# A change to a kernel

A Trainium2 kernel in raw Bass. Each change is traced through the code before it is run; then its result is given, and at the end why.

## The kernel

This version passes the check below. Parts that the changes do not touch are left out, as marked.

~~~python
from contextlib import ExitStack
import numpy as np
from concourse import mybir
F32 = mybir.dt.float32
F32R = mybir.dt.float32r
I32 = mybir.dt.int32
U32 = mybir.dt.uint32
ALU = mybir.AluOpType
ACT = mybir.ActivationFunctionType
AX_X = mybir.AxisListType.X
P = 128
EPS = 1e-5
# ... lines 13 to 38 left out
a_v.1 a_v.2 a_v.3 a_t.3 l_turn3 a_scores.0 l_route l_g.0 l_u.0 l_g.1 a_nT l_cT l_u.1 a_scores.1 l_c.0 l_g.2 a_mix.0
a_scores.2 l_c.1 a_mix.1 e_turn1 a_scores.3 l_u.2 l_g.3 a_mix.2 a_scores.4 l_c.2 l_u.3 l_g.4 a_mix.3 a_scores.5
l_c.3 l_u.4 a_mix.4 a_scores.6 l_down.0 l_down.1 a_mix.5 a_scores.7 l_down.2 a_mix.6 l_down.3 a_mix.7 a_out.0
a_out.1 l_x.0 l_x.1
# ... lines 43 to 45 left out
l_norm a_nexp l_turn3 e_stats l_route l_pick l_hg.0 l_coef l_hu.0 e_apply l_cT l_hg.1 a_nT l_hc.0 a_mix.0 l_hu.1
l_hc.1 a_mix.1 l_hg.2 e_scan l_hu.2 l_hg.3 a_mix.2 l_hu.3 l_hc.2 a_mix.3 l_hg.4 e_sum l_hc.3 l_hu.4 a_mix.4
l_dstats.0 a_mix.5 s_flo a_mix.6 l_dstats.1 l_end.0 a_mix.7 l_end.1 l_astats.0 a_o.0 l_aapply.0 l_astats.1 a_end.0
# ... lines 49 to 63 left out
a_m.0 a_m.1 a_null a_k.0 f_turn.0 f_turn.1 f_ce.0 f_ce.1 a_k.1 f_sw.0 f_me.0 a_kr.0 a_t.0 a_m.2 f_ceT f_sw.1 a_k.2
a_k.3 f_relu.0 f_sw.2 a_t.1 a_m.3 a_kr.1 f_relu.1 f_sw.3 a_kt f_ce2 a_v.0 l_turn2 f_ml.0 f_ml.1 a_t.2 a_v.1 f_me.1
f_ce2T a_t.3 a_v.2 f_ml.2 f_ml.3 a_v.3 f_out.0 l_turn3 f_out.1 l_route a_scores.0 l_g.0 f_out.2 f_out.3 a_nT
a_scores.1 l_u.0 l_g.1 a_mix.0 a_scores.2 a_mix.1 l_u.1 e_turn1 l_g.2 a_scores.3 a_mix.2 l_u.2 l_cT a_scores.4
a_mix.3 l_g.3 l_u.3 l_c.0 a_scores.5 l_g.4 a_mix.4 l_c.1 a_scores.6 l_c.2 a_mix.5 l_u.4 l_c.3 a_scores.7 a_mix.6
l_down.0 l_down.1 l_down.2 a_mix.7 l_down.3 a_out.0 a_out.1 l_x.0 l_x.1
# ... lines 70 to 72 left out
a_ss.2 f_hid.1 a_u.1 a_u.2 f_hid.2 a_ss.3 a_kss f_hid.3 f_ce2 l_turn2 a_u.3 f_ce2_apply l_res f_pick l_norm a_nexp
l_turn3 e_stats f_out.0 l_route l_pick f_out.1 l_hg.0 l_coef f_out.2 f_out.3 f_end_stats a_nT a_mix.0 l_hg.1 e_apply
l_hu.0 a_mix.1 l_hu.1 e_scan a_mix.2 l_cT l_hg.2 l_hu.2 a_mix.3 l_hg.3 l_hc.0 l_hu.3 a_mix.4 l_hc.1 l_hg.4 e_sum
l_hc.2 a_mix.5 l_hc.3 l_hu.4 f_end a_mix.6 l_dstats.0 a_mix.7 l_dstats.1 l_end.0 l_end.1 l_astats.0 a_o.0 l_astats.1
# ... lines 77 to 79 left out
a_m.0 a_m.1 f_turn.0 f_turn.1 a_k.0 a_k.1 f_me.0 f_sw.0 a_t.0 a_m.2 f_ceT f_sw.1 a_k.2 a_k.3 f_sw.2 a_t.1 a_m.3 a_ks
f_relu.0 f_relu.1 f_sw.3 f_pick a_v.0 a_t.2 f_ml.0 a_v.1 f_me.1 a_t.3 f_ce2T f_ml.1 a_v.2 f_ml.2 f_ml.3 l_turn3
# ... lines 82 to 85 left out
f_stats.0 f_stats.1 a_ss.0 f_ce a_ss.1 a_ss.2 f_ce_apply a_ss.3 a_kss.0.0 f_ce2 l_turn2 a_kss.0.1 l_res f_bias
# ... lines 87 to 92 left out
a_m.0 a_m.1 a_k.0 a_null f_turn.0 f_turn.1 a_k.1 f_ce.0 f_ce.1 f_sw.0 a_t.0 a_kr.0 a_m.2 f_sw.1 f_me.0 a_k.2 f_ceT
f_sw.2 f_relu.0 f_relu.1 a_k.3 f_sw.3 f_ce2 a_t.1 a_kr.1 a_m.3 a_kt a_v.0 f_ce2T l_turn2 f_ml.0 f_ml.1 a_t.2 f_me.1
f_ml.2 f_ml.3 a_v.1 a_t.3 f_out.0 a_v.2 f_out.1 l_turn3 f_out.2 a_v.3 l_route a_scores.0 l_g.0 f_out.3 a_nT
a_scores.1 l_g.1 l_u.0 a_mix.0 a_scores.2 l_u.1 l_cT a_mix.1 a_scores.3 l_g.2 l_c.0 a_mix.2 a_scores.4 l_u.2 l_c.1
l_g.3 a_mix.3 a_scores.5 l_u.3 l_c.2 a_mix.4 a_scores.6 l_c.3 l_g.4 l_u.4 a_mix.5 a_scores.7 a_mix.6 l_down.0
l_down.1 l_down.2 l_down.3 a_mix.7 a_out.0 a_out.1 l_x.0 l_x.1
# ... lines 99 to 101 left out
f_hid.1 a_ss.2 a_u.1 f_hid.2 a_u.2 f_ce2 f_hid.3 f_ce2_apply a_kss f_pick a_ss.3 l_turn2 a_u.3 l_res a_nexp l_norm
l_turn3 f_out.0 l_route f_out.1 l_pick f_out.2 l_hg.0 f_out.3 a_nT l_hu.0 l_coef a_mix.0 l_hg.1 a_mix.1 l_cT
f_end_stats l_hc.0 l_hu.1 l_hg.2 a_mix.2 l_hc.1 l_hu.2 a_mix.3 l_hg.3 l_hu.3 l_hc.2 a_mix.4 a_mix.5 l_hg.4 l_hu.4
l_hc.3 f_end a_mix.6 l_dstats.0 l_dstats.1 l_end.0 a_mix.7 l_end.1 l_astats.1 l_astats.0 a_o.0 l_aapply.1 l_aapply.0
# ... lines 106 to 108 left out
a_m.0 a_m.1 a_k.0 f_turn.0 f_turn.1 a_k.1 f_sw.0 a_t.0 a_m.2 f_sw.1 f_me.0 f_ceT f_sw.2 a_k.2 f_relu.0 f_relu.1
a_k.3 f_sw.3 f_pick a_t.1 a_ks a_m.3 a_v.0 f_ce2T f_ml.0 f_ml.1 a_t.2 f_me.1 f_ml.2 f_ml.3 a_v.1 a_t.3 a_nexp a_v.2
# ... lines 111 to 114 left out
f_stats.1 f_stats.0 a_ss.0 f_ce a_ss.1 a_keep f_ce_apply a_ss.2 f_ce2 a_kss.0.0 a_ss.3 l_turn2 a_kss.0.1 l_res
# ... lines 116 to 121 left out
a_m.0 a_m.1 a_null a_k.0 a_k.1 f_turn.0 f_turn.1 f_ce.0 f_ce.1 f_sw.0 a_t.0 a_m.2 a_k.2 f_sw.1 a_kr.0 f_me.0 f_ceT
f_sw.2 a_k.3 f_relu.0 f_relu.1 a_t.1 f_sw.3 a_m.3 a_v.0 a_kr.1 f_ce2 a_kt a_t.2 f_ml.0 a_v.1 f_me.1 a_t.3 f_ml.1
f_ce2T f_ml.2 a_v.2 f_ml.3 a_v.3 a_scores.0 a_nT f_out.0 f_out.1 a_scores.1 f_out.2 f_out.3 a_scores.2 a_mix.0
a_scores.3 a_mix.1 a_scores.4 a_mix.2 a_scores.5 a_mix.3 a_scores.6 a_mix.4 a_scores.7 a_mix.5 a_out.0 a_mix.6 a_mix.7
a_out.1 F_turn.0 F_ce.0
""",
    "DVE": """
f_stats.1 f_stats.0 a_ss.0 f_apply.0 f_apply.1 a_ss.1 f_turn.0 f_turn.1 a_u.0 f_ce f_hid.0 f_route a_null f_ce_apply
f_hid.1 a_ss.2 a_u.1 f_pick f_hid.2 a_u.2 f_hid.3 a_ss.3 f_ce2 a_kss a_u.3 f_ce2_apply a_nexp a_nT f_out.0 f_out.1
f_out.2 f_out.3 f_end_stats a_mix.0 a_mix.1 a_mix.2 f_end a_mix.3 a_mix.4 a_mix.5 a_o.0 a_mix.6 a_mix.7 a_end.0
F_stats.0 F_apply.0 a_o.1 F_turn.0 a_end.1
""",
    "ACT": """
a_m.0 a_m.1 a_k.0 f_turn.0 f_turn.1 a_k.1 f_sw.0 a_t.0 a_m.2 f_sw.1 f_pick f_me.0 f_ceT a_k.2 f_sw.2 a_k.3 a_t.1 f_relu.0
f_relu.1 f_sw.3 a_m.3 a_ks a_v.0 a_t.2 f_ml.0 a_v.1 a_t.3 f_ml.1 f_ce2T f_ml.2 f_me.1 a_v.2 f_ml.3 a_v.3
a_nexp a_scores.0 a_scores.1 a_scores.2 a_scores.3 a_scores.4 a_scores.5 a_scores.6 a_scores.7 F_turn.0
""",
    "POOL": """
f_stats.0 f_stats.1 a_ss.0 a_ss.1 f_ce a_keep f_ce_apply a_ss.2 f_bias a_ss.3 f_ce2 a_kss.0.0 a_kss.0.1 a_kss.1.0 a_kss.1.1
a_scores.0 a_scores.1 f_end_stats a_scores.2 a_scores.3 a_scores.4 a_scores.5 a_scores.6 a_scores.7 a_o.0
F_stats.0 a_o.1
""",
}
# ... lines 145 to 155 stand in the diff
""",
    "POOL": """
f_stats.1 f_ce f_ce_apply f_bias f_ce2 f_zstats.0 f_zstats.1
""",
}
class Signal:
    def __init__(self, sem, per):
        self.sem, self.per = sem, per
    def at(self, g, n=None):
        return g * self.per + (self.per if n is None else n)
class Norm:
    def __init__(self, sb, signal, name, more=0, twice=False):
        self.six = sb(name + "_six", [P, 4, 6])
        self.mv = sb(name + "_mv", [P, 4, 2])
        self.var = sb(name + "_var", [P, 4])
        self.rstd = sb(name + "_rstd", [P, 4])
        self.steps = signal(name + "_steps", 13 + more)
        self.rooted = signal(name + "_rooted", 1)
        self.scale, self.add = (1.0 + EPS, EPS * EPS) if twice else (1.0, EPS)
# ... lines 175 to 182 left out
        self.scale, self.add = (1.0 + EPS, EPS * EPS) if twice else (1.0, EPS)
def program(nc, a, out):
    x = a["L0_attn_x"]
    B, L, D = x.shape
    SEQ = 2
    G = B // SEQ
    T = SEQ * L // P
    N = T * P
    H, DH, NULLS = 16, 64, 2
# ... lines 192 to 195 left out
    J1 = I1 // P
# ... lines 197 to 203 left out
    U = 8
    QW = 4
    with ExitStack() as ctx:
        def sb(name, shape, dt=F32):
            return ctx.enter_context(nc.sbuf_tensor(name, shape, dt))
        def sem(name):
            return ctx.enter_context(nc.semaphore(name))
        def signal(name, per):
            return Signal(sem(name), per)
        bank = [ctx.enter_context(nc.psum_tensor(f"bank{i}", [P, 512], F32)) for i in range(8)]
# ... lines 214 to 247 left out
        w_out = sb("w_out", [P, H * DH // P, P])
        w_nk = Twin("w_nk", H * NULLS)
        w_nulls = sb("w_nulls", [P, P])
# ... lines 251 to 256 left out
        w_sw2 = sb("w_sw2", [P, J1, P])
        w_me = sb("w_me", [P, 2 * P])
        w_c2 = sb("w_c2", [P, 2, P])
# ... lines 260 to 263 left out
        w_ml2 = sb("w_ml2", [P, J1, P])
        b_me = sb("b_me", [P, 2])
        b_f1 = sb("b_f1", [P, 2])
        b_ml = sb("b_ml", [P, J1])
# ... lines 268 to 273 left out
        x1 = sb("x1", [P, T, D])
# ... lines 275 to 316 left out
        pick1 = sb("pick1", [P, 2, T, 8])
# ... lines 318 to 331 left out
        hid_sw = [mixed_flat[:, j, :] for j in range(4)]
        hid_me = [mixed_flat[:, 4 + j, :] for j in range(2)]
        hid_relu = [mixed_flat[:, 6 + j, :] for j in range(2)]
        def k_sumsq(g):
            return (k_square[1] if g else hid_me[0])[:, 0:T * H].rearrange("p (t h) -> p t h", h=H)
        null_rows, null_T = hid_relu[1], hid_sw[3]
        ml_early = [square[:, j, :] for j in range(4)]
        ml_last = [v.rearrange("p t d -> p (t d)") for v in (x1[:], xn[:], xin[:], w0_down[:, 0:4, :])]
        null_slots = null_p[:, :, :, 0:QW * NULLS].rearrange("p t i (q n) -> p t q i n", n=NULLS)
        den_rows, rec_cols = bank[7][:, 2 * P:4 * P], hid_sw[0][:, 2 * P:4 * P]
# ... lines 342 to 345 left out
        late_sum = [hid_sw[1 + i].rearrange("p (m j q) -> p m j q", m=2, q=P) for i in range(2)]
        ce_res = x4[:]
        w_f_raw = [v[:].rearrange("p t d -> p (t d)") for v in (x4m, x4, x3)]
        outT = qT
# ... lines 350 to 457 left out
        def use(g, kind, t=0, k=0):
# ... lines 459 to 493 left out
        a_s = signal("a_s", 6 * U)
        a_odd1 = signal("a_odd1", 2 * U)
        a_exp = signal("a_exp", 2 * H)
        a_mask = signal("a_mask", 2 * H)
        a_late = signal("a_late", U)
        a_nT = signal("a_nT", 1)
        a_nrows = signal("a_nrows", 2)
        a_tot = signal("a_tot", U)
        a_nshare = signal("a_nshare", SEQ)
        a_nn = signal("a_nn", 2)
        a_den = signal("a_den", U)
        a_pv = signal("a_pv", U)
        a_mix = signal("a_mix", 4 * U)
        a_out = signal("a_out", 2)
# ... lines 508 to 511 left out
        f_pick = signal("f_pick", 10 + 2 * T)
        f_coefd = signal("f_coefd", 1)
        f_gap = signal("f_gap", 1)
        f_gu = signal("f_gu", J1)
        f_tanh = signal("f_tanh", J1)
        f_hid = signal("f_hid", 2 * J1)
        f_me = signal("f_me", 2)
        f_meg = signal("f_meg", 2)
        f_ml = signal("f_ml", J1)
        f_mlg = signal("f_mlg", J1)
        f_ce = signal("f_ce", 4)
        f_ced = signal("f_ced", 3)
        f_res = signal("f_res", 2)
        f_cec = signal("f_cec", 2)
        f_r = signal("f_r", 2)
        f_relu = signal("f_relu", 2)
        f_gT = signal("f_gT", 1)
# ... lines 529 to 534 stand in the diff
            return bank[6 + b][:, 0:2 * (P + 8)].rearrange("p (t d) -> p t d", t=2)
        def seq_of(m):
            return m // 8
        def head_of(m, j):
            return 4 * (m // 2 % 4) + 2 * j + m % 2
        def unit_of(c):
            return divmod(c, U // SEQ)
        def k_round(i, k):
            return divmod(2 * i + k, 4)
        def k_pair(i, k):
            r, c = k_round(i, k)
            return 2 * c + r
        def units_ahead(text):
            steps_ahead = [s[0] for s in table(text)]
            return steps_ahead[:steps_ahead.index("e_turn1")].count("a_mix")
        fold_cols = bank[6][:, 0:P]
        def out_bank(g, h):
            return bank[7 if h else 5]
        def down_bank(g, h):
            return bank[(5 if first(g) else 6) if h else 4]
        def turn_bank(g, h):
            return bank[5 - h if ending(g) else 4 + h]
        def ending(g):
            return g == G - 1
        def sw_banks(g, j):
            return (bank[0], bank[1]) if ending(g) and j % 2 else (bank[4], bank[5])
        def me_bank(g, j):
            return bank[2 + j] if ending(g) else bank[7]
        def ml_bank(g, j):
            return bank[2 + j % 2] if ending(g) else bank[4 + j % 2]
        def mix_bank(g, t):
# ... lines 566 to 571 stand in the diff
            return x2[:].rearrange("p t d -> p (t d)") if g == 0 else hid_relu[0]
        def xm_full(g):
            return xin[:].rearrange("p t d -> p (t d)") if ending(g) else conv[:, 2, :]
        def tanh_f(g, j):
            return (kT[:, 0, :], conv[:, 0, :])[j % 2] if ending(g) else conv[:, 1, :]
        def mixed_out(g):
            return x1 if ending(g) else x4m
        def mix_terms(g):
# ... lines 580 to 585 stand in the diff
            return late_sum[c % 2]
        def tiles(h):
            return range(2 * h, 2 * h + 2)
        def half(h):
            return slice(2 * h * P, 2 * h * P + 2 * P)
        def rows3(ap):
            return ap.rearrange("p (t d) -> p t d", t=T)
        POOL_TIME, POOL_IDENT = 1, 4
        POOL_SEL = POOL_IDENT + 7
        POOL_SLOPE = POOL_SEL + 7 + H
        POOL_FILLED = POOL_SLOPE + 8
        ACT_MADE = 15
        block = ctx.enter_context(nc.Block())
        def play(steps, S, **group):
            for name, *rest in S:
                if name.lower() in steps:
# ... lines 602 to 610 left out
        def score_banks(g, c):
            return bank[4:7] if ending(g) and c and c % 2 == 0 else bank[0:3]
# ... lines 613 to 635 left out
        loads2 = [
# ... lines 637 to 650 left out
            *((w_out[32 * j:32 * j + 32, f::2, :], w_out_rows[j, :, :, f, :]) for j in range(QW) for f in range(2)),
        ]
        loads3 = [
# ... lines 654 to 662 left out
            (w_sw2[:], a["L1_ffn_sw_w2"].rearrange("(c p) d -> p c d", p=P)),
            (w_c2[:], a["L1_ffn_me_c2w"].rearrange("(c p) d -> p c d", p=P)),
            (w_f2[:], a["L1_ffn_ce_f2w"].rearrange("(c p) d -> p c d", p=P)),
            (w_f_raw[2], a["L1_ffn_ml_w1"]), (w_ml2[:], a["L1_ffn_ml_w2"].rearrange("(c p) d -> p c d", p=P)),
# ... lines 667 to 704 left out
        def _(pool):
# ... lines 706 to 758 left out
            def s_kvlo(h):
                cols = slice(h * H * DH, (h + 1) * H * DH)
# ... lines 761 to 810 left out
            def k_norms(g, b, part):
                pool.wait_ge(a_kss.sem, a_kss.at(g))
                ts = slice(2 * b, 2 * b + 2)
                hs = slice(H // 2 * part, H // 2 * (part + 1))
                pool.tensor_tensor(rnorm[:, 0, ts, hs], k_sumsq(g)[:, ts, hs], minus_half[:, hs].unsqueeze(1).to_broadcast([P, 2, H // 2]),
                                   ALU.pow).then_inc(a_kroot.sem, 1)
            def mask(g, c):
                for s in range(2):
                    h = 2 * c + s
                    pool.wait_ge(a_exp.sem, a_exp.at(g, 2 * h + 2))
# ... lines 821 to 827 left out
                elif first(g):
                    pool.wait_ge(all_set, 1)
                elif not ending(g):
                    pool.wait_ge(f_e.sem, f_e.at(g - 1))
# ... lines 832 to 839 left out
            def weigh_biases(g):
# ... lines 841 to 845 left out
                terms = mix_terms(g)
                mix_bias = terms[0]
                for e in range(1, E1):
                    if e == E1 - 1:
                        pool.wait_ge(f_bias.sem, f_bias.at(g, e))
                    pool.tensor_tensor(terms[e - 1], row_out[:, e - 1, :].unsqueeze(1).to_broadcast([P, T, D]),
                                       pick1[:, 0, :, e:e + 1].to_broadcast([P, T, D]), ALU.mult).then_inc(f_bias.sem, 1)
# ... lines 853 to 855 left out
            plan("POOL", {
# ... lines 857 to 859 left out
                "f_stats": half_root(n_m), "f_ce": root(n_c), "f_ce_apply": ce_residual2, "f_ce2": root(n_c2),
                "f_bias": weigh_biases, "f_end_stats": root(n_f), "f_zstats": lambda g, h: half_root(n_z)(0, h),
            })
        @block.scalar
        def _(act):
# ... lines 865 to 901 left out
            def s_alibi():
                act.wait_ge(pool_made, POOL_SLOPE)
                for dst, hs, i in ((bias_k0[:, 0:STEEP], slice(0, STEEP), 0), (bias_k0b[:], slice(0, STEEP), 1),
                                   (bias_k1[:, 0:STEEP], slice(0, STEEP), 4), (bias_k0[:, STEEP:H], slice(STEEP, H), 2),
                                   (bias_k1[:, STEEP:H], slice(STEEP, H), 3)):
# ... lines 907 to 918 left out
            def s_kv(i):
                cols = slice(i % 2 * H * DH, (i % 2 + 1) * H * DH)
# ... lines 921 to 925 left out
            def s_null():
                act.wait_ge(pe_made, 1)
                act.wait_ge(pads_zeroed, 1)
                for j in range(QW):
                    rows = slice(32 * j, 32 * j + 32)
# ... lines 931 to 933 left out
            def s_bias():
                act.wait_ge(loaded3, 16 * LOADS3)
                act.activation(w_sw2[:], w_sw2[:], ACT.Copy, scale=0.5).then_inc(f_scaled, 1)
# ... lines 937 to 983 left out
            def xa_cols(g, h):
                act.wait_ge(l_xt.sem, l_xt.at(g, h + 1))
                act.activation(xaT.hi[:, half(h)], down_bank(g, h)[:, half(h)], ACT.Copy).then_inc(l_xc.sem, 1)
            def projected(g, t):
# ... lines 988 to 994 left out
                for k in range(2):
# ... lines 996 to 998 left out
                    elif not first(g):
# ... lines 1000 to 1025 left out
            def null_exps(g):
# ... lines 1027 to 1029 left out
                for k in range(NULLS):
                    last = act.activation(null_slots[:, :, :, :, k], null_s[:, :, :, k].rearrange("p t (q i) -> p t q i", i=QW), ACT.Exp)
                last.then_inc(a_nexp.sem, 1)
            def score_exps(g, c):
                b, _ = unit_of(c)
                home = score_banks(g, c)
                if ending(g) and c > 1:
# ... lines 1037 to 1039 left out
                for s in range(2):
# ... lines 1041 to 1043 left out
                    for j in range(2):
# ... lines 1045 to 1047 left out
                        if h < STEEP:
                            act.activation(early(pr, j)[:, 0, :], k0[:, 0, :], ACT.Exp, bias=bias_k0[:, h:h + 1], scale=by)
                            last = act.activation(early(pr, j)[:, 1, :], k0[:, 1, :], ACT.Exp, bias=bias_k0b[:, h:h + 1], scale=by)
                        else:
                            last = act.activation(early(pr, j), k0, ACT.Exp, bias=bias_k0[:, h:h + 1], scale=by)
                    last.then_inc(a_exp.sem, 1)
                    act.wait_ge(a_s.sem, a_s.at(g, 6 * c + 6))
                    for j in range(2):
                        h = head_of(m, j)
                        by = rnorm[:, 0, 2 * b + 1, h:h + 1]
                        last = act.activation(late(pr, j), home[2][:, 2 * P * s + P * j:2 * P * s + P * (j + 1)], ACT.Exp,
                                              bias=bias_k1[:, h:h + 1], scale=by)
                    last.then_inc(a_exp.sem, 1)
            def f_apply(g, h):
                act.wait_ge(f_turned.sem, f_turned.at(g, h + 1))
                act.activation(xm_full(g)[:, half(h)], turn_bank(g, h)[:, half(h)], ACT.Copy).then_inc(f_cols.sem, 1)
                act.activation(xm.hi[:, half(h)], turn_bank(g, h)[:, half(h)], ACT.Copy).then_inc(f_high.sem, 1)
# ... lines 1065 to 1067 left out
            def f_sw(g, j):
                act.wait_ge(f_gu.sem, f_gu.at(g, j + 1))
                act.activation(tanh_f(g, j), sw_banks(g, j)[0][:], ACT.Tanh, scale=0.5).then_inc(f_tanh.sem, 1)
            def f_me_(g, j):
                act.wait_ge(f_me.sem, f_me.at(g, j + 1))
                act.activation(hid_me[j], me_bank(g, j)[:], ACT.Gelu, bias=b_me[:, j:j + 1]).then_inc(f_meg.sem, 1)
            def f_ml_(g, j):
# ... lines 1075 to 1077 left out
                act.activation(hid_ml(g)[j], ml_bank(g, j)[:], ACT.Gelu, bias=b_ml[:, j:j + 1]).then_inc(f_mlg.sem, 1)
# ... lines 1079 to 1081 left out
            def f_relu_(g, j):
                act.wait_ge(f_r.sem, f_r.at(g, j + 1))
                act.activation(hid_relu[j], bank[6 + j][:], ACT.Relu, bias=b_f1[:, j:j + 1]).then_inc(f_relu.sem, 1)
# ... lines 1085 to 1087 left out
            plan("ACT", {
# ... lines 1089 to 1093 left out
                "f_turn": f_apply, "f_pick": f_route, "f_sw": f_sw, "f_me": f_me_, "f_ml": f_ml_,
                "f_cet": f_ce_apply, "f_relu": f_relu_, "f_ce2t": f_ce2_apply,
            })
        @block.vector
        def _(dve):
# ... lines 1099 to 1172 left out
            def s_bias():
# ... lines 1174 to 1183 left out
                link(V.tensor_copy(w_nulls[:], bank[3][:, 3 * P:]))
# ... lines 1185 to 1219 left out
            def half_stats(norm, g, h, tile):
                s = norm.steps[h]
                for t in tiles(h):
                    V.bn_stats(norm.six[:, t, :], tile(t)).then_inc(s.sem, 1)
                dve.wait_ge(s.sem, s.at(g, 2))
                for t in tiles(h):
# ... lines 1226 to 1229 left out
            def half_apply(norm, g, h, dst, tile):
                dve.wait_ge(norm.rooted[h].sem, norm.rooted[h].at(g))
                for t in tiles(h):
                    V.tensor_scalar(dst[:, t, :], tile(t), norm.mv[:, t, 0:1], norm.rstd[:, t:t + 1],
                                    ALU.subtract, ALU.mult).then_inc(norm.steps[h].sem, 1)
            def half_residual(norm, g, h, dst, normed, res):
                dve.wait_ge(norm.steps[h].sem, norm.steps[h].at(g, 7))
                ts = slice(2 * h, 2 * h + 2)
                V.tensor_tensor(dst[:, ts, :], normed[:, ts, :], res[:, ts, :], ALU.add).then_inc(norm.steps[h].sem, 1)
# ... lines 1239 to 1269 left out
            def l_res(g):
                apply(n_y, g, xn, lambda t: bank[3][:, t * P:(t + 1) * P])
                add_residual(n_y, g, x1, xn, xin)
                dve.wait_ge(n_y.steps.sem, n_y.steps.at(g))
                stats(n_l, g, lambda t: x1[:, t, :])
            def l_norm(g):
                apply(n_l, g, xn, lambda t: x1[:, t, :])
# ... lines 1277 to 1284 left out
            def l_xl(g, h):
                dve.wait_ge(l_xc.sem, l_xc.at(g, h + 1))
                low(xaT[:, half(h)], down_bank(g, h)[:, half(h)])
            def l_route(g):
                s = l_pick
                dve.wait_ge(l_routed.sem, l_routed.at(g, 1))
                parts = bank[3][:, 0:T * 16].rearrange("p (t k e) -> p t e k", k=2, e=8)
                V.tensor_reduce(logit0[:], parts, AX_X, ALU.add).then_inc(s.sem, 1)
# ... lines 1293 to 1333 left out
            def l_end(g, h):
# ... lines 1335 to 1337 left out
                half_residual(n_d, g, h, x2n, xn, x1)
# ... lines 1339 to 1343 left out
            def a_null(g):
                dve.wait_ge(a_nulls.sem, a_nulls.at(g))
                parts = bank[3][:, 0:2 * T * H * NULLS].rearrange("p (t k c) -> p t c k", k=2, c=H * NULLS)
                V.tensor_reduce(null_s[:].rearrange("p t h n -> p t (h n)"), parts, AX_X, ALU.add).then_inc(a_nullc.sem, 1)
            def a_sums(g, t):
# ... lines 1349 to 1352 left out
                elif not first(g):
# ... lines 1354 to 1382 left out
                V.tensor_tensor(null_sum[:], pairs[:, :, :, 0], pairs[:, :, :, 1], ALU.add).then_inc(a_nrows.sem, 1)
            def a_mixes(g, c):
                s = a_mix
                b, q = unit_of(c)
                dve.wait_ge(a_den.sem, a_den.at(g, c + 1))
                V.transpose(den_rows, bank[7][:, 0:2 * P]).then_inc(s.sem, 1)
                if c == 0:
                    dve.wait_ge(a_nrows.sem, a_nrows.at(g))
                blocks = slice(8 * b, 8 * b + 8)
                dve.wait_ge(s.sem, s.at(g, 4 * c + 1))
                V.tensor_tensor(den[:], den_rows[:, 0::32], null_sum[:, blocks, q], ALU.add).then_inc(a_tot.sem, 1)
                if q == 0 and b:
                    dve.wait_ge(a_nshare.sem, a_nshare.at(g, b))
                dve.wait_ge(a_tot.sem, a_tot.at(g, c + 1))
                V.reciprocal(recip[:, q, :], den[:]).then_inc(s.sem, 1)
                dve.wait_ge(s.sem, s.at(g, 4 * c + 2))
# ... lines 1399 to 1405 stand in the diff
                    parts = recip[:].rearrange("p q k -> p k q").unsqueeze(3).to_broadcast([P, 2 * QW, QW, NULLS])
                    V.tensor_tensor(share, share, parts, ALU.mult).then_inc(a_nshare.sem, 1)
                    dve.wait_ge(a_nshare.sem, a_nshare.at(g, b + 1))
                    V.transpose(null_T[:, half(b)], null_rows[:, half(b)]).then_inc(a_nn.sem, 1)
            def a_out_(g, h):
                dve.wait_ge(a_out.sem, a_out.at(g, h + 1))
                half_stats(n_o, g, h, lambda t: out_bank(g, h)[:, t * P:(t + 1) * P])
            def a_end(g, h):
                if not first(g):
                    dve.wait_ge(n_f.steps.sem, n_f.steps.at(g - 1))
                half_apply(n_o, g, h, x3, lambda t: out_bank(g, h)[:, t * P:(t + 1) * P])
                dve.wait_ge(a_kept.sem, a_kept.at(g))
                half_residual(n_o, g, h, x3, x3, x2)
            def f_stats(g, h):
                dve.wait_ge(n_o.steps[h].sem, n_o.steps[h].at(g))
                half_stats(n_m, g, h, lambda t: x3[:, t, :])
            def f_apply(g, h):
                half_apply(n_m, g, h, x4m, lambda t: x3[:, t, :])
            def f_lows(g, h):
                dve.wait_ge(f_high.sem, f_high.at(g, h + 1))
                V.tensor_tensor(xm.lo[:, half(h)], turn_bank(g, h)[:, half(h)], xm.hi[:, half(h)].bitcast(F32), ALU.subtract).then_inc(f_low.sem, 1)
# ... lines 1427 to 1434 left out
            def f_ce2(g):
# ... lines 1436 to 1455 left out
            def f_pick_(g):
# ... lines 1457 to 1460 left out
                dve.wait_ge(f_gap.sem, f_gap.at(g))
                V.tensor_scalar(wt1[:, :, 0], gap1[:], -0.5, 0.5, ALU.mult, ALU.add).then_inc(s.sem, 1)
                V.tensor_scalar(wt1[:, :, 1], gap1[:], 0.5, 0.5, ALU.mult, ALU.add).then_inc(s.sem, 1)
                dve.wait_ge(s.sem, s.at(g, k + 1))
                for j in range(2):
                    V.tensor_tensor(pick1[:, j, :, :], expert_no[:], idf1[:, :, j:j + 1].to_broadcast([P, T, 8]), ALU.is_equal).then_inc(s.sem, 1)
                dve.wait_ge(s.sem, s.at(g, k + 5))
                for j in range(2):
                    V.tensor_tensor(pick1[:, j, :, :], pick1[:, j, :, :], wt1[:, :, j:j + 1].to_broadcast([P, T, 8]), ALU.mult).then_inc(s.sem, 1)
                dve.wait_ge(s.sem, s.at(g, k + 7))
                V.tensor_tensor(pick1[:, 0, :, :], pick1[:, 0, :, :], pick1[:, 1, :, :], ALU.add).then_inc(f_coefd.sem, 1)
            def f_sw(g, j):
                s = f_hid
                dve.wait_ge(f_tanh.sem, f_tanh.at(g, j + 1))
                gate, up = sw_banks(g, j)
                V.scalar_tensor_tensor(out=hid_sw[j], in0=tanh_f(g, j), scalar=1.0, in1=gate[:], op0=ALU.add, op1=ALU.mult).then_inc(s.sem, 1)
# ... lines 1477 to 1499 stand in the diff
                dve.wait_ge(stored.sem, stored.at(g))
                half_residual(n_z, 0, h, x4, x1, x3)
            def f_end_stats(g):
                dve.wait_ge(f_eb.sem, f_eb.at(g))
                stats(n_f, g, lambda t: x4m[:, t, :])
            def f_end(g):
                apply(n_f, g, x4m, lambda t: x4m[:, t, :])
                dve.wait_ge(stored.sem, stored.at(g))
                add_residual(n_f, g, x4, x4m, x3)
            plan("DVE", {
                "s_phase": s_phase, "s_shift": s_shift, "s_gain": s_gain, "s_decay": s_decay, "s_gain2": s_gain2, "s_w0": s_w0, "s_scale": s_scale, "s_raw": s_raw,
                "s_qlo": s_qlo, "s_v2": s_v2, "s_bias": s_bias, "s_nk": s_nk, "s_split": s_split, "s_flo": s_flo,
                "e_stats": e_stats, "e_apply": e_apply, "e_scan": e_scan, "e_sum": e_sum, "l_turn2": l_turn2, "l_res": l_res,
                "l_norm": l_norm, "l_turn3": l_turn3, "l_ct": l_cT, "l_xl": l_xl, "l_route": l_route, "l_pick": l_pick_, "l_coef": l_coef, "l_hg": l_hg_, "l_hu": l_hu_,
                "l_hc": l_hc_, "l_dstats": l_down_, "l_end": l_end, "l_astats": a_stats, "l_aapply": a_apply,
                "a_null": a_null, "a_ss": a_sums, "a_kss": a_ksums, "a_u": a_units,
                "a_nexp": a_nexp_, "a_nt": a_nrows_, "a_mix": a_mixes, "a_o": a_out_, "a_end": a_end,
                "f_stats": f_stats, "f_apply": f_apply, "f_turn": f_lows, "f_route": f_route, "f_pick": f_pick_, "f_ce": f_ce_,
                "f_ce_apply": f_ce_apply, "f_ce2": f_ce2, "f_ce2_apply": f_ce2_apply, "f_hid": f_sw, "f_out": f_out,
                "f_end_stats": f_end_stats, "f_end": f_end, "f_gen": f_gen_, "f_zstats": z_stats, "f_zend": z_end,
            })
        @block.tensor
        def _(pe):
# ... lines 1523 to 1531 left out
            def turn(dst, src):
                for t in range(4):
                    last = nc.tensor.transpose(dst[:, t * P:(t + 1) * P], src(t), ident[:])
                return last
# ... lines 1536 to 1548 left out
            def s_turn():
                pe.wait_ge(loaded2, 16 * LOADS2)
                for i in range(2):
                    last = nc.tensor.transpose(bank[0][:, (i + 1) * P:(i + 2) * P], ce_raw[i], ident[:])
                for f in range(2):
                    for j in range(QW):
                        last = mm(bank[0][32 * j:32 * j + 32, 3 * P + 32 * f:3 * P + 32 * f + 32], nv_rows[:, 32 * f:32 * f + 32], ident[0:32, 0:32],
                                  start=True, stop=True)
                last.then_inc(pe_made, 1)
# ... lines 1558 to 1561 left out
                for i in range(3):
                    last = nc.tensor.transpose(bank[7][:, i * P:(i + 1) * P], me_raw[i], ident[:])
                last.then_inc(pe_made, 1)
# ... lines 1565 to 1578 left out
            def s_fold4(part):
                if part == 0:
                    pe.wait_ge(l_pick.sem, l_pick.at(0, 1))
                    pe.wait_ge(nv_made, QW)
                    for c in range(8):
                        mm(bank[3][:, 3 * P:], nv_pad[:, c, :], w_out[:, c, :], start=(c == 0), stop=(c == 7))
                elif part == 1:
# ... lines 1586 to 1591 left out
                else:
                    pe.wait_ge(l_hc.sem, l_hc.at(0))
                    pe.wait_ge(nk_kept, 1)
                    for j in range(2):
                        js = slice(j * P, (j + 1) * P)
# ... lines 1597 to 1601 left out
                    for c in range(8):
                        last = mm(fold_cols[:, 8 + 4 * c:12 + 4 * c], wqT[:, c, :], nk_zT[:, 4 * c:4 * c + 4], start=True, stop=True)
                    last.then_inc(pe_made, 1)
            def e_turn1(g):
# ... lines 1606 to 1608 left out
                elif g >= 2:
                    ahead = turn1_unit(g - 2)
                    if ahead:
                        pe.wait_ge(a_tot.sem, a_tot.at(g - 2, ahead))
                    elif g >= 3:
                        pe.wait_ge(f_eb.sem, f_eb.at(g - 3))
# ... lines 1615 to 1625 left out
            def l_route(g):
                pe.wait_ge(l_low.sem, l_low.at(g, 1))
                for t in range(T):
                    last = mm_twin(bank[3][:, 16 * t:16 * t + 16], xlT[:, t * P:(t + 1) * P], w0_router)
                last.then_inc(l_routed.sem, 1)
            def without_f(g):
                return known(g) and g < 2
            def l_cT(g):
                pe.wait_ge(l_coefd.sem, l_coefd.at(g))
                if not without_f(g):
                    pe.wait_ge(f_eb.sem, f_eb.at(g - 2, 3 * E1))
                for t in range(T):
                    last = nc.tensor.transpose(bank[6][0:E0, t * P:(t + 1) * P], pick0[:, 0, t, :], ident[:])
                last.then_inc(l_routed.sem, 1)
            def l_g_(g, j):
                if j:
                    pe.wait_ge(l_hg.sem, l_hg.at(g, j))
                elif not without_f(g):
                    pe.wait_ge(f_eb.sem, f_eb.at(g - 2, E1))
                mm3(bank[4][:], w0_gate[:, j * P:(j + 1) * P], xlT).then_inc(l_g.sem, 1)
            def l_u_(g, j):
                if j:
                    pe.wait_ge(l_hu.sem, l_hu.at(g, j))
                elif not without_f(g):
                    pe.wait_ge(f_eb.sem, f_eb.at(g - 2, 2 * E1))
# ... lines 1651 to 1657 left out
            def l_down_(g, t):
# ... lines 1659 to 1661 left out
                for j in range(J0 + 1):
                    last = mm(down_bank(g, t // 2)[:, t * P:(t + 1) * P], hid0[:, j, t * P:(t + 1) * P], w0_down[:, j, :],
                              start=(j == 0), stop=(j == J0))
                last.then_inc(l_down.sem, 1)
            def half_turn(dst, h, src):
                for t in tiles(h):
                    last = nc.tensor.transpose(dst[:, t * P:(t + 1) * P], src[:, t, :], ident[:])
                return last
            def mirror_odd(dst, ts, src):
                for t in ts:
                    last = nc.tensor.transpose(dst[:, t * P:(t + 1) * P], src(t), ident[:, ::-1] if t % 2 else ident[:])
                return last
            def l_x(g, h):
                pe.wait_ge(n_a.steps[h].sem, n_a.steps[h].at(g))
                mirror_odd(down_bank(g, h), tiles(h), lambda t: xa[:, t, :]).then_inc(l_xt.sem, 1)
            def a_null(g):
# ... lines 1678 to 1683 left out
                for t in range(T):
                    last = mm_twin(bank[3][:, 64 * t:64 * t + 64], xaT[:, t * P:(t + 1) * P], w_nk)
                last.then_inc(a_nulls.sem, 1)
# ... lines 1687 to 1708 left out
            def a_kr(g, r):
# ... lines 1710 to 1712 left out
                for c in range(4):
                    last = mm(bank[3][32 * c:32 * c + 32, :], sel_k[:, r, :], k_square[c], start=(r == 0), stop=(r == 1),
                              skip_group_check=True)
                last.then_inc(a_ksum.sem, 1)
# ... lines 1717 to 1731 left out
            def a_scores(g, c):
                if c == 0:
                    pe.wait_ge(a_took.sem, a_took.at(g))
                elif not ending(g) or c == 1:
                    pe.wait_ge(a_exp.sem, a_exp.at(g, 4 * c))
                elif c == 2:
                    pe.wait_ge(f_eb.sem, f_eb.at(g - 1, 3 * E1))
                else:
                    pe.wait_ge(a_exp.sem, a_exp.at(g, 4 * c - 4))
                seq = seq_of(2 * c)
                home = score_banks(g, c)
                unseen = 0 if ending(g) and c == 2 else 64
                def part(i):
                    return 2 * (c % 4) + i, seq
                def early_keys(s, i, k):
                    rs, cs, (p, b), n = slice(64 * s, 64 * s + 64), slice(64 * k, 64 * k + 64), part(i), 2 * P - unseen * k
                    return mm(home[s][cs, 2 * P * (i + 1) - n:2 * P * (i + 1)], kT[rs, p, 2 * P * b + 64 * k:2 * P * b + 64 * k + 64],
                              qT[rs, p, 2 * P * (b + 1) - n:2 * P * (b + 1)], start=True, stop=True)
                def late_keys(s, i, k):
                    rs, cs, (p, b), n = slice(64 * s, 64 * s + 64), slice(64 * k, 64 * k + 64), part(i), P - unseen * (1 - k)
# ... lines 1752 to 1771 left out
            def a_nT_(g):
                pe.wait_ge(a_nexp.sem, a_nexp.at(g))
                if ending(g):
                    pe.wait_ge(a_nullc.sem, a_nullc.at(g, 1))
                else:
                    pe.wait_ge(l_pick.sem, l_pick.at(g + 1, 1))
                mirror_odd(bank[3], range(T), lambda t: null_p[:, t, :, :].rearrange("p i r -> p (i r)")).then_inc(a_nT.sem, 1)
            def a_mix_(g, c):
                b, q = unit_of(c)
                quad = [(slice(32 * i, 32 * i + 32), QW * q + i, probs[(2 * c + i % 2) % 4], i // 2) for i in range(QW)]
                pe.wait_ge(a_mask.sem, a_mask.at(g, 4 * c + 4))
                if c:
                    pe.wait_ge(a_tot.sem, a_tot.at(g, c))
                elif first(g):
                    pe.wait_ge(all_set, 1)
                else:
                    pe.wait_ge(f_eb.sem, f_eb.at(g - 1))
# ... lines 1789 to 1795 stand in the diff
                for i, (rs, h, pr, j) in enumerate(quad):
                    last = mm(den[rs, P:2 * P], ones[:], late_home(g, c)[:, i % 2, j, ::-1], start=True, stop=True, skip_group_check=True)
# ... lines 1798 to 1803 stand in the diff
                    fs = slice(32 * f, 32 * f + 32)
                    for rs, h, pr, j in quad:
                        mm(parts[f][rs, 0:P], val[:, 2 * b, h, fs], early(pr, j)[:, 0, :], start=True, stop=True, skip_group_check=True)
                    for rs, h, pr, j in quad:
                        mm(parts[f][rs, P:2 * P], val[:, 2 * b, h, fs], early(pr, j)[:, 1, ::-1], start=True, stop=False, skip_group_check=True)
                    for rs, h, pr, j in quad:
                        last = mm(parts[f][rs, P:2 * P], val[:, 2 * b + 1, h, fs], late(pr, j)[:, ::-1], start=False, stop=True, skip_group_check=True)
                last.then_inc(a_pv.sem, 1)
            def a_out_(g, h):
                if h == 0:
                    pe.wait_ge(a_mix.sem, a_mix.at(g, 4 * (U // 2)))
                    if ending(g):
# ... lines 1816 to 1826 stand in the diff
                    last = mm(out_bank(g, h)[:, ts], null_T[:, ts], w_nulls[:], start=False, stop=True)
                last.then_inc(a_out.sem, 1)
            def f_turn(g, h):
                if first(g) and h == 0:
                    pe.wait_ge(f_scaled, 3)
                    pe.wait_ge(f_split, 3)
                pe.wait_ge(n_m.steps[h].sem, n_m.steps[h].at(g))
                if not ending(g) and h == 0:
                    pe.wait_ge(l_low.sem, l_low.at(g + 1, 3))
                half_turn(turn_bank(g, h), h, x4m).then_inc(f_turned.sem, 1)
            def f_ce_(g, h):
                pe.wait_ge(f_cols.sem, f_cols.at(g, h + 1))
                if not ending(g) and h == 0:
                    pe.wait_ge(l_low.sem, l_low.at(g + 1))
                for t in tiles(h):
                    last = mm(ce_and_logits(h)[:, t % 2, :], xm_full(g)[:, t * P:(t + 1) * P], w_cr[:], start=True, stop=True)
                last.then_inc(f_ce.sem, 1)
            def f_sw(g, j):
                js = slice(j * P, (j + 1) * P)
# ... lines 1846 to 1848 left out
                elif not ending(g):
                    pe.wait_ge(f_hid.sem, f_hid.at(g, 2 * j))
                elif j >= 2:
# ... lines 1852 to 1854 left out
                cols = half(1) if ending(g) and j == 1 else slice(0, N)
                mm3(gate[:, cols], w_sw1[:, js], xm[:, cols])
                mm3(up[:, cols], w_sw3[:, js], xm[:, cols]).then_inc(f_gu.sem, 1)
            def f_sw_ahead(g):
                gate, up = sw_banks(g, 1)
                pe.wait_ge(f_low.sem, f_low.at(g, 1))
                mm3(gate[:, half(0)], w_sw1[:, P:2 * P], xm[:, half(0)])
                mm3(up[:, half(0)], w_sw3[:, P:2 * P], xm[:, half(0)])
            def f_me_ahead(g, j):
                pe.wait_ge(f_cols.sem, f_cols.at(g, 1))
                mm(me_bank(g, j)[:, half(0)], w_me[:, j * P:(j + 1) * P], xm_full(g)[:, half(0)], start=True, stop=True)
            def f_me_(g, j):
                js = slice(j * P, (j + 1) * P)
                if ending(g):
                    pe.wait_ge(f_cols.sem, f_cols.at(g))
                elif j:
                    pe.wait_ge(f_meg.sem, f_meg.at(g, 1))
                    pe.wait_ge(f_relu.sem, f_relu.at(g, 2))
# ... lines 1873 to 1875 left out
                cols = half(1) if ending(g) else slice(0, N)
                mm(me_bank(g, j)[:, cols], w_me[:, js], xm_full(g)[:, cols], start=True, stop=True).then_inc(f_me.sem, 1)
            def f_ml_(g, j):
                js = slice(j * P, (j + 1) * P)
                if ending(g) and j < 2:
                    pe.wait_ge(f_meg.sem, f_meg.at(g, j + 1))
                elif j < 2:
# ... lines 1883 to 1886 left out
            def f_ce_apply(g):
                pe.wait_ge(n_c.steps.sem, n_c.steps.at(g))
                if ending(g):
                    pe.wait_ge(f_pick.sem, f_pick.at(g, 2))
                turn(bank[6], lambda t: ce_rows[:, t, :]).then_inc(f_ce.sem, 1)
            def f_relu_(g, j):
                js = slice(j * P, (j + 1) * P)
                pe.wait_ge(f_cec.sem, f_cec.at(g, 1))
                if ending(g) and j:
                    pe.wait_ge(f_pick.sem, f_pick.at(g, 2))
                    pe.wait_ge(f_ced.sem, f_ced.at(g, 2))
                elif j:
                    pe.wait_ge(f_meg.sem, f_meg.at(g, 1))
                mm(bank[6 + j][:], w_f1[:, js], ce_T, start=True, stop=True).then_inc(f_r.sem, 1)
            def f_ce2(g):
                pe.wait_ge(f_relu.sem, f_relu.at(g))
                for t in range(T):
                    ts = slice(t * P, (t + 1) * P)
                    for j in range(2):
                        last = mm(bank[6][:, ts], hid_relu[j][:, ts], w_f2[:, j, :], start=(j == 0), stop=(j == 1))
                last.then_inc(f_ce.sem, 1)
            def f_ce2_apply(g):
                pe.wait_ge(n_c2.steps.sem, n_c2.steps.at(g))
                turn(bank[6], lambda t: ce_rows[:, t, :]).then_inc(f_gT.sem, 1)
            def f_out(g, t):
                ts = slice(t * P, (t + 1) * P)
                if t == 0:
                    pe.wait_ge(f_mlg.sem, f_mlg.at(g))
                    pe.wait_ge(f_meg.sem, f_meg.at(g))
                    if ending(g):
                        pe.wait_ge(f_hid.sem, f_hid.at(g))
                    else:
# ... lines 1919 to 1931 stand in the diff
                pe.wait_ge(f_mlg.sem, f_mlg.at(g))
                for t in tiles(h):
                    done = mm(gen_bank(h)[:, t * P:(t + 1) * P], ce_T[:, t * P:(t + 1) * P], w_gen[:], start=True, stop=True)
                done.then_inc(f_gen.sem, 1)
            plan("PE", {
                "s_warm": s_warm, "f_warm": f_warm, "s_turn": s_turn, "s_nkz": s_nkz, "s_fold1": s_fold1, "s_fold2": s_fold2, "s_fold3": s_fold3, "s_fold4": s_fold4,
                "e_turn1": e_turn1, "l_turn2": l_turn2, "l_turn3": l_turn3, "l_route": l_route, "l_ct": l_cT,
                "l_g": l_g_, "l_u": l_u_, "l_c": l_c_, "l_down": l_down_,
                "l_x": l_x, "a_null": a_null, "a_m": a_m, "a_k": a_k, "a_kr": a_kr, "a_kt": a_kt, "a_t": a_t, "a_v": a_v,
                "a_scores": a_scores, "a_nt": a_nT_, "a_mix": a_mix_, "a_out": a_out_,
                "f_turn": f_turn, "f_swa": f_sw_ahead, "f_mea": f_me_ahead, "f_ce": f_ce_, "f_sw": f_sw, "f_me": f_me_, "f_ml": f_ml_,
                "f_cet": f_ce_apply, "f_relu": f_relu_, "f_ce2": f_ce2, "f_ce2t": f_ce2_apply, "f_out": f_out, "f_gen": f_gen_,
            })
def build(nc, inputs):
    arrays, args = {}, {}
    for name, value in inputs.items():
# ... lines 1948 to 1960 left out
~~~

## The check

Each version is built for the chip and then run in the instruction-level simulator with its race detector on. The run must end, and the outputs must be finite and agree with the reference within bounds. A version can fail by a data race, a semaphore race, a deadlock, NaN or inf, wrong values, a read of memory that it has not written, or a refusal by the build. The simulator fills memory that was never written with NaN and refuses most reads of bytes that still belong to an earlier tile.

## Change 1, to the kernel above

~~~diff
--- before.py
+++ after.py
@@ -145,11 +145,11 @@
 LAST_F = {
     "PE": """
 f_warm.1 f_swa f_mea.1 f_mea.0 f_turn.1 f_ce.1 f_me.0 f_sw.0 f_me.1 f_ml.0 f_sw.1 f_ml.1 f_ml.2 f_ceT f_ml.3 f_sw.2
-f_relu.0 f_relu.1 f_sw.3 f_ce2 f_out.0 f_out.1 f_ce2T f_out.2 f_gen.0 f_out.3 f_gen.1
+f_relu.0 f_relu.1 f_sw.3 f_ce2 f_out.0 f_out.1 f_ce2T f_out.2 f_gen.0 f_gen.1 f_out.3
 """,
     "DVE": """
 f_stats.1 f_apply.1 f_turn.1 f_ce f_route f_ce_apply f_hid.0 f_pick f_hid.1 f_hid.2 f_hid.3 f_ce2 f_ce2_apply
-f_out.0 f_out.1 f_out.2 f_gen.0 f_zstats.0 f_out.3 f_gen.1 f_zstats.1 f_zend.0 f_zend.1
+f_out.0 f_out.1 f_out.2 f_gen.0 f_gen.1 f_zstats.0 f_out.3 f_zstats.1 f_zend.0 f_zend.1
 """,
     "ACT": """
 f_turn.1 f_me.0 f_sw.0 f_me.1 f_ml.0 f_ml.1 f_pick f_ceT f_ml.2 f_sw.1 f_sw.2 f_relu.0 f_relu.1 f_sw.3 f_ml.3 f_ce2T
@@ -529,6 +529,7 @@
         f_e = signal("f_e", T)
         f_gen = signal("f_gen", 2)
         f_gend = signal("f_gend", T)
+        f_part = sem("f_part")
         f_bias = signal("f_bias", 5)
         f_eb = signal("f_eb", E1 * T)
         def ce_and_logits(b):
@@ -566,6 +567,8 @@
             return bank[(4, 5, 0, 1)[t]] if ending(g) else bank[4 + t]
         def hid_ml(g):
             return ml_last if g == G - 2 else ml_early
+        def part_bank(g, t, e):
+            return bank[{0: 1, 1: 7, 3: 4}[e]] if ending(g) and t == T - 1 else mix_bank(g, t)
         def gen_bank(h):
             return bank[2 + h]
         def tanh_l0(g):
@@ -580,6 +583,8 @@
             if g >= G - 2:
                 return [rows3(conv[:, k, :]) for k in ((1, 2, 3) if ending(g) else (0, 3, 3))]
             return (ce_rows[:], ce_res, ce_res)
+        def pv_bank(g, c):
+            return bank[4 if ending(g) and c == U - 1 else 3]
         def late_home(g, c):
             if ending(g):
                 return conv[:, 1 + c % 2, :].rearrange("p (m j q) -> p m j q", m=2, q=P)
@@ -1399,7 +1404,7 @@
                 V.transpose(rec_cols.rearrange("p (n i) -> p n i", i=32), recip[:, q, :].unsqueeze(2).to_broadcast([P, 2 * QW, 32])).then_inc(s.sem, 1)
                 dve.wait_ge(s.sem, s.at(g, 4 * c + 3))
                 dve.wait_ge(a_pv.sem, a_pv.at(g, c + 1))
-                V.tensor_tensor(outT[:, 2 * q:2 * q + 2, half(b)], bank[3][:].rearrange("p (f n) -> p f n", f=2),
+                V.tensor_tensor(outT[:, 2 * q:2 * q + 2, half(b)], pv_bank(g, c)[:].rearrange("p (f n) -> p f n", f=2),
                                 rec_cols.unsqueeze(1).to_broadcast([P, 2, 2 * P]), ALU.mult).then_inc(s.sem, 1)
                 if q == U // SEQ - 1:
                     share = null_rows.rearrange("p (k r) -> p k r", r=32)[:, blocks, 0:QW * NULLS].rearrange("p k (q n) -> p k q n", n=NULLS)
@@ -1477,23 +1482,33 @@
                 dve.wait_ge(s.sem, s.at(g, 2 * j + 1))
                 V.tensor_tensor(hid_sw[j], hid_sw[j], up[:], ALU.mult).then_inc(s.sem, 1)
             def f_out(g, t):
-                dve.wait_ge(f_e.sem, f_e.at(g, t + 1))
+                last = ending(g) and t == T - 1
+                if last:
+                    dve.wait_ge(f_gend.sem, f_gend.at(0, T))
+                else:
+                    dve.wait_ge(f_e.sem, f_e.at(g, t + 1))
                 if t == 0:
                     dve.wait_ge(f_bias.sem, f_bias.at(g))
                 acc = mixed_out(g)[:, t, :]
                 for n, e in enumerate((0, 1, 3) if ending(g) else range(E1)):
                     if n:
                         dve.wait_ge(f_eb.sem, f_eb.at(g, (3 if ending(g) else E1) * t + n))
-                    V.scalar_tensor_tensor(out=acc, in0=mix_bank(g, t)[:, e * P:(e + 1) * P], scalar=pick1[:, 0, t, e:e + 1],
-                                           in1=acc if n else mix_terms(g)[0][:, t, :], op0=ALU.mult, op1=ALU.add).then_inc(f_eb.sem, 1)
+                    if last and n < 2:
+                        dve.wait_ge(f_part, n + 1)
+                    elif last:
+                        dve.wait_ge(f_e.sem, f_e.at(g))
+                    V.scalar_tensor_tensor(out=acc, in0=part_bank(g, t, e)[:, e * P:(e + 1) * P], scalar=pick1[:, 0, t, e:e + 1],
+                                           in1=acc if n or last else mix_terms(g)[0][:, t, :], op0=ALU.mult, op1=ALU.add).then_inc(f_eb.sem, 1)
             def f_gen_(g, h):
                 dve.wait_ge(f_gen.sem, f_gen.at(0, h + 1))
-                dve.wait_ge(f_eb.sem, f_eb.at(g, 3 * (2 * h + 2)))
+                dve.wait_ge(f_eb.sem, f_eb.at(g, 3 * (2 + h)))
                 for t in tiles(h):
                     V.scalar_tensor_tensor(out=x1[:, t, :], in0=gen_bank(h)[:, t * P:(t + 1) * P], scalar=pick1[:, 0, t, 2:3],
-                                           in1=x1[:, t, :], op0=ALU.mult, op1=ALU.add).then_inc(f_gend.sem, 1)
+                                           in1=mix_terms(g)[0][:, t, :] if t == T - 1 else x1[:, t, :], op0=ALU.mult, op1=ALU.add).then_inc(f_gend.sem, 1)
             def z_stats(g, h):
                 dve.wait_ge(f_gend.sem, f_gend.at(0, 2 * h + 2))
+                if h:
+                    dve.wait_ge(f_eb.sem, f_eb.at(g, 3 * T))
                 half_stats(n_z, 0, h, lambda t: x1[:, t, :])
             def z_end(g, h):
                 half_apply(n_z, 0, h, x1, lambda t: x1[:, t, :])
@@ -1789,7 +1804,7 @@
                 if c == turn1_unit(g):
                     pe.wait_ge(l_conv.sem, l_conv.at(g + 2, 2))
                 den = bank[7][:, 0:2 * P]
-                parts = [bank[3][:, 2 * P * f:2 * P * (f + 1)] for f in range(2)]
+                parts = [pv_bank(g, c)[:, 2 * P * f:2 * P * (f + 1)] for f in range(2)]
                 for rs, h, pr, j in quad:
                     mm(den[rs, 0:P], ones[:], early(pr, j)[:, 0, :], start=True, stop=True, skip_group_check=True)
                 pe.wait_ge(a_late.sem, a_late.at(g, c + 1))
@@ -1798,6 +1813,8 @@
                 last.then_inc(a_den.sem, 1)
                 if c == 0:
                     pe.wait_ge(a_nrows.sem, a_nrows.at(g, 1))
+                elif ending(g) and c == U - 1:
+                    pe.wait_ge(a_exp.sem, a_exp.at(g, 4 * U - 4))
                 else:
                     pe.wait_ge(a_mix.sem, a_mix.at(g, 4 * c))
                 for f in range(2):
@@ -1816,11 +1833,16 @@
                         pe.wait_ge(a_exp.sem, a_exp.at(g, 4 * U - 4))
                     else:
                         pe.wait_ge(l_hu.sem, l_hu.at(g + 1))
+                elif not ending(g):
+                    pe.wait_ge(a_mix.sem, a_mix.at(g))
                 else:
-                    pe.wait_ge(a_mix.sem, a_mix.at(g))
+                    pe.wait_ge(a_tot.sem, a_tot.at(g))
+                    pe.wait_ge(a_mix.sem, a_mix.at(g, 4 * U - 4))
                 for t in tiles(h):
                     ts = slice(t * P, (t + 1) * P)
                     for c in range(8):
+                        if ending(g) and t == T // 2 and c == 6:
+                            pe.wait_ge(a_mix.sem, a_mix.at(g))
                         mm(out_bank(g, h)[:, ts], outT[:, c, ts], w_out[:, c, :], start=(c == 0), stop=False)
                     if t == 2 * h:
                         pe.wait_ge(a_nn.sem, a_nn.at(g, h + 1))
@@ -1919,13 +1941,17 @@
                         pe.wait_ge(f_cec.sem, f_cec.at(g))
                 out_b = mix_bank(g, t)
                 for j in range(J1):
-                    mm(out_b[:, 0:P], hid_sw[j][:, ts], w_sw2[:, j, :], start=(j == 0), stop=(j == J1 - 1))
+                    first_part = mm(out_b[:, 0:P], hid_sw[j][:, ts], w_sw2[:, j, :], start=(j == 0), stop=(j == J1 - 1))
                 for j in range(2):
-                    mm(out_b[:, P:2 * P], hid_me[j][:, ts], w_c2[:, j, :], start=(j == 0), stop=(j == 1))
+                    second_part = mm(part_bank(g, t, 1)[:, P:2 * P], hid_me[j][:, ts], w_c2[:, j, :], start=(j == 0), stop=(j == 1))
+                if ending(g) and t == T - 1:
+                    first_part.then_inc(f_part, 1)
+                    second_part.then_inc(f_part, 1)
+                    pe.wait_ge(f_eb.sem, f_eb.at(g, 3))
                 if not ending(g):
                     mm(out_b[:, 2 * P:3 * P], ce_T[:, ts], w_gen[:], start=True, stop=True)
                 for j in range(J1):
-                    done = mm(out_b[:, 3 * P:], hid_ml(g)[j][:, ts], w_ml2[:, j, :], start=(j == 0), stop=(j == J1 - 1))
+                    done = mm(part_bank(g, t, 3)[:, 3 * P:], hid_ml(g)[j][:, ts], w_ml2[:, j, :], start=(j == 0), stop=(j == J1 - 1))
                 done.then_inc(f_e.sem, 1)
             def f_gen_(g, h):
                 pe.wait_ge(f_cec.sem, f_cec.at(g))
~~~

### Trace

1. The hunks in order.
 - LAST_F: PE becomes `f_gen.0 f_gen.1 f_out.3`; DVE becomes `f_gen.0 f_gen.1 f_zstats.0 f_out.3 f_zstats.1`.
 - New raw semaphore `f_part`.
 - `part_bank`: for the last tile of the ending group, expert 0 in bank 1, expert 1 in bank 7, expert 3 in bank 4.
 - `pv_bank`: bank 4 instead of 3 for the ending group's unit 7.
 - DVE `a_mixes` reads `pv_bank`.
 - DVE `f_out`, `f_gen_` and `z_stats`: new waits on `f_gend`, `f_part`, `f_e` and `f_eb`; tile 3 of `x1` is now started by `f_gen_`.
 - PE `a_mix_`: `parts` in `pv_bank`; unit 7 waits on `a_exp` instead of `a_mix`.
 - PE `a_out_`: the wait is split into `a_tot`, `a_mix` 28 and a later full `a_mix`.
 - PE `f_out`: two `f_part` increments, a wait on `f_eb`, and `part_bank` destinations.

2. Sizes. U = 8 and SEQ = 2, so `unit_of(7)` is (b, q) = (1, 3). Halves cover tiles 0-1 and 2-3, and `f_pick` waits and banks are laid out for T = 4. The ending mix uses experts (0, 1, 3), so `f_eb` gains 3 per tile there, 12 in all. Its capacity `E1 * T` is larger, which matters only to a following group, and none follows.

3. `pv_bank` at unit 7. Is bank 4 still being read as scores when PE writes the products? `score_banks` gives bank[4:7] to c = 2, 4, 6 and banks 0-2 to c = 7. `score_exps` increments `a_exp` twice per s, so 4 per unit. `a_exp.at(g, 4 * U - 4)` is 28, which means units 0 to 6 have been read by ACT. Unit 6 is the last user of bank 4, so the WAR is ordered. On PE itself, `a_scores.6` precedes `a_mix.7` in the printed ending table.

4. What went with the displaced wait `a_mix.at(g, 28)`? It guarded bank 3 against DVE's unit-6 read. Unit 7 no longer writes bank 3. The denominators in bank 7 are guarded separately: `pe.wait_ge(a_tot.sem, a_tot.at(g, c))` stands before them, and `a_tot` 7 follows both DVE's transpose out of bank 7 and its read of `den_rows`. Probabilities are only read here. Nothing is left uncovered.

5. DVE side: `a_pv.at(g, 8)` is waited on before bank 4 is read, and `last.then_inc(a_pv.sem, 1)` sits on the final matmul. The Trainium skill's TensorE page states that MATMULs complete in program order, so all of `parts` has landed. The start/stop pattern per quadrant is that of bank 3, with no other group open in bank 4: a_out.0 uses bank 5.

6. Who takes bank 4 next? `turn_bank` gives bank 5 to F_turn.0 and bank 4 to f_turn.1. Both come after a_out.1 on PE, which waits on the full `a_mix` before its c = 6 product. Warm-up matmuls are left out, but `f_warm.1` also follows a_out.1 in the tables. DVE's read of bank 4 carries the unit-7 final `a_mix` increment, so the order holds.

7. a_out.1 started early. It writes bank 7, where `den` and `den_rows` live. Can DVE still touch bank 7? After the `a_tot` increment of unit 7, DVE uses `recip`, `rec_cols` (in `hid_sw[0]`, SBUF) and bank 4. `a_tot.at(g)` is 8, and that add waited for the transpose at 4c + 1. Bank 7 is therefore quiet and no PSUM collision is possible.

8. `outT` reads in a_out.1. Unit (b, q) writes `outT[:, 2 * q:2 * q + 2, half(b)]`. Units 4, 5, 6 fill chunks 0-5 of half 1, and `a_mix` 28 covers them. Chunks 6-7 come from unit 7. At t = 2, c = 6 PE waits for `a_mix.at(g)` = 32, before the first read of chunk 6; t = 3 follows in queue order. For h = 0 the test t == 2 never fires, and that branch keeps its own wait for half 0. Cycle check: DVE's unit 7 needs only `a_den` and `a_pv` from a_mix.7, already issued on PE. No deadlock.

9. PE f_out.3 banks. `mix_bank(g, 3)` is bank 1, last used by f_sw.3; f_out.0 waited on the full `f_hid`. Bank 7: last written by f_relu.1 and read by ACT into `hid_relu[1]`; f_ce2 on PE waits `f_relu.at(g)`, the full count, earlier in the queue. f_ce2 and f_ce2T both use bank 6, so no later reader of bank 7 exists. Bank 4: held tile 0's mix, read three times by DVE; `pe.wait_ge(f_eb.sem, f_eb.at(g, 3))` is the third read. All three overwrites are ordered.

10. Do the `f_part` increments mark the right work? `first_part` is the j = J1 - 1 matmul and `second_part` the j = 1 matmul of expert 1. Both increments come from one queue with in-order completion, so value 1 means bank 1 is ready and value 2 means bank 7 is ready. Only one (g, t) uses the semaphore, so it starts at 0. The increment is attached to the matmul itself, as the PSUM page asks. Attaching it after a later instruction was emitted relies on `mm`, whose body is left out, returning an instruction handle, as other `mm(...).then_inc` lines show.

11. Does DVE read a bank while PE writes it? At `f_part` 1 DVE reads bank 1, while PE writes bank 7 then bank 4. At 2 it reads bank 7, with PE in bank 4. Expert 3 waits `f_e.at(g)` = 4 before reading bank 4. f_gen.1 writes bank 3 and precedes f_out.3 on PE, and DVE's read of bank 3 is gated by `f_gen` 2. No shared bank at any moment.

12. `x1` accumulation, run by hand. f_out.0, .1, .2 bring `f_eb` to 9. f_gen.0 waits 3 * 2 = 6, covering tiles 0 and 1. f_gen.1 waits 3 * 3 = 9, covering tile 2. Tile 3 takes `in1=mix_terms(g)[0][:, t, :]`: is that term ready? DVE waited the full `f_bias` at f_out.0, and no printed line rewrites conv[:, 1, :] later. Tile 3 of `x1` is thereby written before f_out.3 reads it: f_out.3 waits `f_gend.at(0, T)` = 4. Then n = 1 waits `f_eb` 10 and n = 2 waits 11, each after the preceding write. Every term is added once: bias, generator, 0, 1, 3.

13. `z_stats`: h = 0 waits `f_gend` 2. h = 1 waits `f_gend` 4 plus `f_eb` 12, so tile 3 is complete after f_out.3. The two halves keep separate `norm.steps`, and POOL's f_zstats order 0, 1 matches DVE's.

14. Cycle check over LAST_F. DVE f_gen.1 needs PE f_gen.1, which needs `f_cec` and `f_mlg`, both fed before DVE f_out.0. PE f_out.3 needs only DVE f_out.0. DVE f_out.3 needs PE f_out.3. No loop closes. Operands are legal: each DVE instruction takes one PSUM input, in f32.

15. Weighing. No fault was found. The riskiest access is the early a_out.1 write to bank 7, closed by `pe.wait_ge(a_tot.sem, a_tot.at(g))`. Next is the reuse of bank 4 in f_out.3, closed by `f_eb.at(g, 3)`. The left-out `mm` and `f_warm` bodies leave a little doubt. The forecast is a pass.

Verdict before the run: it passes the check (chance of passing: 90 in 100).

### Result

The version passed the check. It also gave the right result on a Trainium2 chip.

## Why change 1 passed

A near version failed with a data race:

~~~text
PsumBankConflict: PSUM bank conflict (core 0): DVE READ(bank1) and the earlier PE WRITE(bank1) both use PSUM bank 1, partitions 0-31, and nothing orders them: the earlier instruction is PE instruction #5994 and engine DVE is only synchronized with PE instructions through #5988.
Prior Instruction I-15226 :  PE Matmult out=[dt.float32@bank1_set+384:[[512, 128], [1, 128]]] in=[dt.float32@w_ml2_set+384:[[512, 128], [1, 128]], dt.float32@square_set+1920:[[2048, 128], [1, 128]]] start_tensor_calc=False stop_tensor_calc=True tile_size=(128, 128) tile_position=(0, 0)  update:S[f_e]++1
[cut]
~~~

From that version to this one (the hunks that bear on the fault; one other is left out):

~~~diff
--- before.py
+++ after.py
@@ -568,4 +568,6 @@
         def hid_ml(g):
             return ml_last if g == G - 2 else ml_early
+        def part_bank(g, t, e):
+            return bank[{0: 1, 1: 7, 3: 4}[e]] if ending(g) and t == T - 1 else mix_bank(g, t)
         def gen_bank(h):
             return bank[2 + h]
@@ -1496,5 +1498,5 @@
                     elif last:
                         dve.wait_ge(f_e.sem, f_e.at(g))
-                    V.scalar_tensor_tensor(out=acc, in0=mix_bank(g, t)[:, e * P:(e + 1) * P], scalar=pick1[:, 0, t, e:e + 1],
+                    V.scalar_tensor_tensor(out=acc, in0=part_bank(g, t, e)[:, e * P:(e + 1) * P], scalar=pick1[:, 0, t, e:e + 1],
                                            in1=acc if n or last else mix_terms(g)[0][:, t, :], op0=ALU.mult, op1=ALU.add).then_inc(f_eb.sem, 1)
             def f_gen_(g, h):
@@ -1953,12 +1944,13 @@
                     first_part = mm(out_b[:, 0:P], hid_sw[j][:, ts], w_sw2[:, j, :], start=(j == 0), stop=(j == J1 - 1))
                 for j in range(2):
-                    second_part = mm(out_b[:, P:2 * P], hid_me[j][:, ts], w_c2[:, j, :], start=(j == 0), stop=(j == 1))
+                    second_part = mm(part_bank(g, t, 1)[:, P:2 * P], hid_me[j][:, ts], w_c2[:, j, :], start=(j == 0), stop=(j == 1))
                 if ending(g) and t == T - 1:
                     first_part.then_inc(f_part, 1)
                     second_part.then_inc(f_part, 1)
+                    pe.wait_ge(f_eb.sem, f_eb.at(g, 3))
                 if not ending(g):
                     mm(out_b[:, 2 * P:3 * P], ce_T[:, ts], w_gen[:], start=True, stop=True)
                 for j in range(J1):
-                    done = mm(out_b[:, 3 * P:], hid_ml(g)[j][:, ts], w_ml2[:, j, :], start=(j == 0), stop=(j == J1 - 1))
+                    done = mm(part_bank(g, t, 3)[:, 3 * P:], hid_ml(g)[j][:, ts], w_ml2[:, j, :], start=(j == 0), stop=(j == J1 - 1))
                 done.then_inc(f_e.sem, 1)
             def f_gen_(g, h):
~~~

The easiest place to break was PE's f_out.3, now that DVE starts reading before `f_e` is complete. `f_part` reaches 1 after the last `w_sw2` matmul, so DVE may read bank 1 while PE still has two `w_c2` and four `w_ml2` matmuls to run.

The rule comes from the Trainium skill's PSUM page, and the message applies it: two engines must not use one bank and quadrant at once, even at disjoint columns. `part_bank` meets it. Expert 0 stays in bank 1, expert 1 goes to bank 7 and expert 3 to bank 4. The reuse of bank 4 waits for tile 0's three reads with `pe.wait_ge(f_eb.sem, f_eb.at(g, 3))`.

The near version kept all three in `mix_bank(g, 3)`, bank 1. Its message names a PE write from `w_ml2_set+384` that increments `f_e`, instruction #5994, with DVE synchronized only through #5988. Six matmuls, two plus four, follow `first_part` up to and including that write, so #5988 is likely `first_part` and the read likely expert 0's.

Early a_out.1 into bank 7 is held by `pe.wait_ge(a_tot.sem, a_tot.at(g))`, and its first read of chunk 6 by the full `a_mix` wait.

The trace in hindsight. The forecast was right, and step 11 decided it: at each `f_part` value DVE reads a bank that PE no longer writes. Step 9 supplies the other half, the WAR on banks 1, 7 and 4.

One clause of step 14 does not hold; Recounted: `a_exp` 28 covers units 0 to 6, `a_mix` 28 covers chunks 0 to 5 of half 1, and `f_eb` runs 9, 10, 11, 12 at tile 3.

Step 14's "both fed before DVE f_out.0" is true of `f_mlg`, which PE's f_out.0 waits for. It is not true of `f_cec`, if its second increment follows PE's f_ce2T, as the names suggest (the lines that raise it are left out): the PE table runs f_ce2T after f_out.1. No cycle comes of it, because f_ce2T waits only on `n_c2`, and DVE's f_ce2_apply stands ahead of f_out.0 in the DVE table. Steps 6 and 10 rested on the left-out `f_warm` and `mm`. The pass settles that the build accepts the late `then_inc` and that no cycle closes.

To carry over. When a consumer is let in on part of a PSUM tile's matmuls, check which bank and quadrants the producer's remaining matmuls write: disjoint columns of one bank and quadrant still conflict, so unless the remaining matmuls there wait for the early read, each early-read part needs its own bank or quadrants and a wait for their previous reader.
